# A change to a kernel

A Trainium2 kernel in Tile. Each change is traced through the code before it is run; then its result is given, and at the end why.

## The inputs

From the reference program:

~~~python
kernel_name = 'mk_hybrid_d2_jaxref_r8_2f08df'
~~~

The reference program's inputs, by name, type and shape:

~~~text
L0_attn_a_hidden_states: float32 [1, 1024, 256]
L0_attn_a_Wq: float32 [256, 256]
L0_attn_a_bq: float32 [256]
L0_attn_a_Wk: float32 [256, 256]
L0_attn_a_bk: float32 [256]
L0_attn_a_Wv: float32 [256, 256]
L0_attn_a_bv: float32 [256]
L0_attn_a_Wo: float32 [256, 256]
L0_attn_a_bo: float32 [256]
L0_attn_a_truth_gate: float32 [1]
L0_attn_a_balance_gate: float32 [1]
L0_attn_a_order_gate: float32 [1]
L0_attn_a_justice_gate: float32 [1]
L0_attn_a_harmony_gate: float32 [1]
L0_attn_b_Wq: float32 [256, 192]
L0_attn_b_Wk: float32 [256, 192]
L0_attn_b_Wv: float32 [256, 384]
L0_attn_b_Wa: float32 [256, 6]
L0_attn_b_Wb: float32 [256, 6]
L0_attn_b_Wg: float32 [256, 384]
L0_attn_b_Wo: float32 [384, 256]
L0_attn_b_conv_wq: float32 [192, 4]
L0_attn_b_conv_wk: float32 [192, 4]
L0_attn_b_conv_wv: float32 [384, 4]
L0_attn_b_A_log: float32 [6]
L0_attn_b_dt_bias: float32 [6]
L0_attn_b_norm_weight: float32 [64]
L0_ffn_W_up: float32 [1024, 256]
L0_ffn_W_gate: float32 [1024, 256]
L0_ffn_W_down: float32 [256, 1024]
L1_attn_a_key: float32 [2, 256, 256]
L1_attn_a_value: float32 [2, 256, 256]
L1_attn_a_Wqkv: float32 [768, 256]
L1_attn_a_Wproj: float32 [256, 256]
L1_attn_a_bproj: float32 [256]
L1_attn_b_Wqd: float32 [256, 64]
L1_attn_b_Wqu: float32 [64, 256]
L1_attn_b_Wqr: float32 [64, 1024]
L1_attn_b_Wkvd: float32 [256, 64]
L1_attn_b_Wku: float32 [64, 256]
L1_attn_b_Wvu: float32 [64, 256]
L1_attn_b_Wkr: float32 [256, 64]
L1_attn_b_Wo: float32 [256, 256]
L1_ffn_gate_w: float32 [8, 256]
L1_ffn_w_up: float32 [704, 256]
L1_ffn_w_gate: float32 [704, 256]
L1_ffn_w_down: float32 [256, 704]
L1_ffn_up_A: float32 [8, 16, 256]
L1_ffn_up_B: float32 [8, 704, 16]
L1_ffn_gate_A: float32 [8, 16, 256]
L1_ffn_gate_B: float32 [8, 704, 16]
L1_ffn_down_A: float32 [8, 16, 704]
L1_ffn_down_B: float32 [8, 256, 16]
~~~

## The kernel

This version passes the check below. Parts that the changes do not touch are left out, as marked.

~~~python
from collections import deque
from contextlib import ExitStack
from functools import partial
import numpy as np
import concourse.bacc as bacc
import concourse.bass as bass
import concourse.tile as tile
from concourse import bass_isa, mybir
from concourse._compat import with_exitstack
from concourse.bass_utils import run_bass_kernel_spmd
F32 = mybir.dt.float32
AF = mybir.ActivationFunctionType
ALU = mybir.AluOpType
AX = mybir.AxisListType
PSUM = bass.MemoryType.PSUM
P = 128
S = 1024
D = 256
NT = S // P
KC = D // P
HALF = 512
NH = 16
RD, NOPE = 64, 16
DQK = RD + NOPE
DH, DK, DV = 6, 32, 64
FF = 1024
# ... lines 27 to 35 stand in the diff
    pe, dve, act, pool = nc.tensor, nc.vector, nc.scalar, nc.gpsimd
    const = ctx.enter_context(tc.tile_pool(name="const", bufs=1))
    xpool = ctx.enter_context(tc.tile_pool(name="x", bufs=1))
    def load(p, name, src, shape, eng=None):
        t = p.tile(shape, F32, tag=name, name=name)
        (eng or nc.sync).dma_start(out=t, in_=src)
        return t
    def rows(ap):
        return ap.rearrange("(k p) n -> p k n", p=P)
    def everywhere(p, name, n):
        return load(p, name, w[name].partition_broadcast(P), [P, n])
    copies = [0]
    def evacuate(dst, src):
        copies[0] += 1
        if copies[0] % 2:
            dve.tensor_copy(dst, src)
        else:
            act.copy(dst, src)
    x = xpool.tile([P, NT, D], F32, tag="x", name="x")
    for i in range(NT):
        nc.sync.dma_start(out=x[:, i, :], in_=w["x"][i * P : (i + 1) * P, :])
    sq = load(const, "squares", w["squares"].rearrange("n p m -> p n m"), [P, SPREAD + 4, P])
    ident = sq[:, IDENT, :]
    ones = const.tile([P, P], F32, tag="ones", name="ones")
# ... lines 60 to 63 left out
    norms = ctx.enter_context(tc.tile_pool(name="ln", bufs=2))
    HT = HALF // P
    class Norm:
        def __init__(self):
            self.xT = xpool.tile([P, KC, S], F32, tag="xT", name="xT", bufs=2)
            self.left = [self.steps(hf) for hf in range(2)]
        def steps(self, hf):
            tiles = range(hf * HT, (hf + 1) * HT)
            mv = norms.tile([P, HT, 2], F32, tag="mv", name="mv")
            for n, i in enumerate(tiles):
                st = norms.tile([P, 6], F32, tag="st", name="st")
# ... lines 75 to 81 left out
            for n, i in enumerate(tiles):
                xn = norms.tile([P, D], F32, tag="xn", name="xn")
                dve.tensor_scalar(xn, x[:, i, :], mv[:, n, 0:1], rstd[:, n : n + 1], ALU.subtract, ALU.mult)
                pt = self.bank()[:, : KC * P].rearrange("p (k n) -> p k n", k=KC)
# ... lines 86 to 89 left out
        def step(self, hf, bank):
            self.bank = bank
            if self.left[hf] is not None and next(self.left[hf], self) is self:
                self.left[hf] = None
            return self.left[hf] is not None
        def need(self, hf, bank):
            while self.step(hf, bank):
                pass
    def mm(ps, pairs):
        for n, (a, b) in enumerate(pairs):
            pe.matmul(ps, lhsT=a, rhs=b, start=(n == 0), stop=(n == len(pairs) - 1))
    def project_T(pp, tag, wt, c0, n, srcs, use, bufs=2):
        for hf in range(2):
            ps = pp.tile([P, HALF], F32, tag=tag, name=tag, bufs=bufs)
            mm(
                ps[:n],
                [(wt[:, k, c0 : c0 + n], srcs[:, k, hf * HALF : (hf + 1) * HALF]) for k in range(KC)],
            )
            use(slice(hf * HALF, (hf + 1) * HALF), ps[:n])
    GH = 4
# ... lines 110 to 113 left out
        for u, (g, hf) in enumerate(UNITS):
# ... lines 115 to 122 left out
        maxima, weights, sums, turned = {}, {}, {}, {}
        O = {}
        chores = deque()
        def bank(name="ln"):
            return pp.tile([P, HALF], F32, tag="st", name=name, bufs=3)
# ... lines 128 to 223 left out
            raw = ap.tile([P, HALF], F32, tag="raw", name="raw", bufs=1)
# ... lines 225 to 303 left out
    def values(pp, V, i, pairs, bias=None):
        ps = pp.tile([P, HALF], F32, tag="st", name="pv", bufs=3)[:, :D]
        mm(ps, pairs)
        src = ps.rearrange("p (h d) -> p h d", d=16)
        if bias is None:
            evacuate(V[:, i, :, :16], src)
        else:
            dve.tensor_tensor(V[:, i, :, :16], src, bias.rearrange("p (h d) -> p h d", d=16), ALU.add)
# ... lines 312 to 314 left out
        ps = bank("po")[:, :D]
# ... lines 316 to 319 left out
        xT = norm.xT
# ... lines 321 to 324 left out
        def bank(name="ln"):
            return pp.tile([P, HALF], F32, tag="st", name=name, bufs=3)
# ... lines 327 to 350 left out
    def attn_a(wt, norm, after):
        with (
            tc.tile_pool(name="a1", bufs=1) as a1,
            tc.tile_pool(name="a2", bufs=2) as a2,
            tc.tile_pool(name="a_ps", bufs=2, space=PSUM) as pp,
# ... lines 356 to 374 left out
    def attn_c(wt, norm, after):
        with (
            tc.tile_pool(name="c1", bufs=1) as a1,
            tc.tile_pool(name="c2", bufs=2) as a2,
            tc.tile_pool(name="c_ps", bufs=2, space=PSUM, reuse_waits="tile") as pp,
# ... lines 380 to 386 left out
    def attn_d(wt, wo, free, norm, after):
        xT = norm.xT
        scale = float(DQK) ** -0.5
        with (
            tc.tile_pool(name="d1", bufs=1) as a1,
            tc.tile_pool(name="d_ps", bufs=2, space=PSUM, reuse_waits="tile") as pp,
        ):
            for hf in range(2):
                norm.need(hf, lambda: pp.tile([P, HALF], F32, tag="st", name="ln", bufs=3))
# ... lines 396 to 399 left out
            V = a1.tile([P, NT, NH, 32], F32, tag="V", name="V")
            blank_values(V)
            latents = ExitStack()
            a2 = latents.enter_context(tc.tile_pool(name="d2", bufs=2))
# ... lines 404 to 408 left out
                by = a2.tile([P, HALF], F32, tag="by", name="by")
# ... lines 410 to 418 left out
            def beside(out_a, out_b, wn, c0, a, b, cols):
                for r, dst, src in ((0, out_a, a), (RD, out_b, b)):
                    pe.matmul(
                        dst, lhsT=wt[wn][r : r + RD, c0 : c0 + P], rhs=src[r : r + RD, cols], start=True, stop=True
# ... lines 423 to 440 left out
            with tc.tile_pool(name="d3", bufs=2) as a2:
# ... lines 442 to 447 left out
        dve.tensor_reduce(part, wt, AX.X, ALU.add, apply_absolute_value=True)
# ... lines 449 to 458 left out
    def ffn(wt, norm, after):
        xT = norm.xT
        with (
            tc.tile_pool(name="f2", bufs=2, reuse_waits="tile") as f2,
            tc.tile_pool(name="f_ps", bufs=2, space=PSUM, reuse_waits="tile") as pp,
        ):
            def bank():
                return pp.tile([P, HALF], F32, tag="po", name="ln")
            norm.need(0, bank)
            for hf in range(2):
                cols = slice(hf * HALF, (hf + 1) * HALF)
                hT = f2.tile([P, FF // P, HALF], F32, tag="hT", name="hT")
                for e in range(FF // P):
                    pu = pp.tile([P, HALF], F32, tag="pu", name="pu")
                    pg = pp.tile([P, HALF], F32, tag="pg", name="pg")
                    for ps, wn in ((pu, "f_wu"), (pg, "f_wg")):
                        mm(ps, [(wt[wn][:, k, e * P : (e + 1) * P], xT[:, k, cols]) for k in range(KC)])
                    sl = f2.tile([P, HALF], F32, tag="sl", name="sl")
                    act.activation(sl, pu, AF.Silu)
                    dve.tensor_tensor(hT[:, e, :], sl, pg, ALU.mult)
                    if e >= 1:
                        (after if hf else norm).step(1 - hf, bank)
                for t in range(HALF // P):
                    i = hf * (HALF // P) + t
                    po = bank()[:, :D]
                    mm(po, [(hT[:, e, t * P : (t + 1) * P], wt["f_wd"][:, e, :]) for e in range(FF // P)])
                    dve.tensor_tensor(x[:, i, :], x[:, i, :], po, ALU.add)
# ... lines 486 to 744 stand in the diff
            tc.tile_pool(name="m1", bufs=1, reuse_waits="tile") as m1,
            tc.tile_pool(name="m2", bufs=2, reuse_waits="tile") as m2,
            tc.tile_pool(name="m_ps", bufs=3, space=PSUM, reuse_waits="tile") as pp,
        ):
            def bank(tag, name):
                return pp.tile([P, HALF], F32, tag=tag, name=name, bufs=2 if tag == "py" else 3)
            for hf in range(2):
                norm.need(hf, lambda: bank("py", "ln"))
            pairs = [(hf, e) for hf in range(2) for e in range(HIDC)]
            banks, z, hs, ld, tops_of = {}, {}, {}, {}, {}
            def part(n):
                hf, e = pairs[n]
                rows_ = min(P, HID - e * P)
                return hf, slice(hf * HALF, (hf + 1) * HALF), e, rows_, slice(e * P, e * P + rows_)
            def base(n):
                if n in banks or n >= len(pairs):
                    return
                hf, cols, e, r, es = part(n)
                banks[n] = bank("pu", "pu"), bank("pg", "pg")
                for ps, wn in zip(banks[n], ("m_up", "m_gate_w")):
                    for k in range(KC):
                        pe.matmul(ps[:r], lhsT=wt[wn][:, k, es], rhs=xT[:, k, cols], start=(k == 0), stop=False)
            masks = [m1.tile([P, S], F32, tag=f"mask{n}", name=f"mask{n}") for n in range(5)]
            pl = bank("py", "pl")[:, : NT * EXP].rearrange("p (c e) -> p c e", e=EXP)
# ... lines 769 to 772 left out
            with tc.tile_pool(name="m3", bufs=1) as m3:
                lg = m3.tile([P, NT, EXP], F32, tag="lg", name="lg")
                dve.tensor_copy(lg, pl)
                shape = [P, NT, EXP]
# ... lines 777 to 779 left out
                first = m3.tile([P, NT], F32, tag="first", name="first")
# ... lines 781 to 793 left out
                sums = m3.tile([P, 2], F32, tag="sums", name="sums")
# ... lines 795 to 798 left out
                pt = bank("py", "pt2")[:, :2]
# ... lines 800 to 808 left out
                for c in range(0, NT, 4):
                    pt = bank("py", "ptm")[: 4 * EXP]
# ... lines 811 to 832 left out
                    hs[hf] = m2.tile([P, HIDC, HALF], F32, tag="hs", name="hs")
# ... lines 834 to 859 left out
            def down(hf):
                for t in range(HALF // P):
                    i = hf * (HALF // P) + t
                    ts = slice(t * P, (t + 1) * P)
                    po = bank(("pu", "pg")[t % 2], "po")[:, :D]
# ... lines 865 to 902 left out
    def load_c(p):
        t = {n: load(p, n, rows(w[n]), [P, w[n].shape[0] // P, w[n].shape[1]]) for n in ("c_wq", "c_wk", "c_wv", "c_wo")}
        t["c_bo"] = everywhere(p, "c_bo", D)
        return t
    def load_d(p):
        t = {n: load(p, n, rows(w[n]), [P, w[n].shape[0] // P, w[n].shape[1]]) for n in ("d_wqd", "d_wkvd", "d_wkr")}
        for n in ("d_wqr", "d_wn", "d_wvu", "cos", "sin"):
            t[n] = load(p, n, w[n], list(w[n].shape))
        return t
    def load_m(p):
        t = {
            n: load(p, n, rows(w[n]), [P, w[n].shape[0] // P, w[n].shape[1]], pool)
            for n in ("m_gate", "m_up", "m_gate_w", "m_down", "m_up_A", "m_gate_A", "m_down_A")
        }
        for n in ("m_up_B", "m_gate_B", "m_down_B", "m_order", "m_spread"):
            t[n] = load(p, n, w[n], list(w[n].shape), pool)
        return t
    def load_f(p):
        t = {}
        with (
            tc.tile_pool(name="f_raw", bufs=2) as rp,
            tc.tile_pool(name="f_tot", bufs=1, space=PSUM) as pp,
        ):
            for n in ("f_wu", "f_wg", "f_wd"):
                k, m = w[n].shape[0] // P, w[n].shape[1]
                raw = rp.tile([P, k, m], F32, tag="raw", name="raw")
                nc.sync.dma_start(out=raw, in_=rows(w[n]))
# ... lines 930 to 937 stand in the diff
            wa = load_a(pa)
            wf = load_f(w0)
            wb = load_b(w0)
            n_f = Norm()
            attn_a(wa, n_a, n_f)
        n_b = Norm()
# ... lines 944 to 949 stand in the diff
        wm = load_m(w1)
        wo = load(w1, "d_wo", rows(w["d_wo"]), [P, NH // GH, D])
        n_m = Norm()
        attn_c(wc, n_c, n_m)
        right.close()
        wd = load_d(right.enter_context(tc.tile_pool(name="w_d", bufs=1, side="right")))
        n_d = Norm()
        moe(wm, n_m, n_d)
        n_m = Norm()
        attn_d(wd, wo, right.close, n_d, n_m)
        moe(wm, n_m, None)
    for i in range(NT):
# ... lines 962 to 971 stand in the diff
    cos, sin = np.tile(np.cos(ang), (1, 2)).T, np.tile(np.sin(ang), (1, 2)).T
    sin = np.concatenate([-sin[: RD // 2], sin[RD // 2 :]])
    kind, expert, rank = np.arange(4 * EXP)[:, None] // EXP, np.arange(4 * EXP)[:, None] % EXP, c // RANK
    one, two = ((kind == j) & (expert == rank) for j in range(2))
    every = rank == rank
    spread = [one, two, 1.0 * two - one, (kind == 2) & every, (kind == 3) & every]
    c32 = {
        "m_spread": np.stack([np.asarray(s, np.float32) for s in spread], 1),
        "squares": np.stack([np.asarray(s, np.float32) for s in squares]),
        "cos": np.tile(cos, (2, 1)),
        "sin": np.tile(sin, (2, 1)),
        "extra": (np.arange(P) % 32 == 16)[:, None],
        "m_order": np.tile(np.arange(EXP, 0, -1), (P, 1)),
    }
    return {k: np.ascontiguousarray(v, dtype=np.float32) for k, v in c32.items()}
def _layouts(i):
    i = {k: np.asarray(v) for k, v in i.items()}
    def pad_heads(wt):
        return np.pad(wt.reshape(-1, NH, 16), ((0, 0), (0, 0), (0, 16))).reshape(-1, NH * 32)
    a, b, c, d, m = "L0_attn_a_", "L0_attn_b_", "L1_attn_a_", "L1_attn_b_", "L1_ffn_"
    w = {"x": i[a + "hidden_states"].reshape(S, D)}
    for n in "qk":
        w["a_w" + n] = pad_heads(i[a + "W" + n].T)
        w["a_b" + n] = pad_heads(i[a + "b" + n][None]).reshape(4, P).T
# ... lines 996 to 1005 left out
    cq, ck, cv = (qkv[:, n].reshape(NH * 16, D).T for n in range(3))
# ... lines 1007 to 1041 left out
~~~

## The check

Each version is built for the chip and then run in the instruction-level simulator with its race detector on. The run must end, and the outputs must be finite and agree with the reference within bounds. A version can fail by a data race, a semaphore race, a deadlock, NaN or inf, wrong values, a read of memory that it has not written, or a refusal by the build. The simulator fills memory that was never written with NaN and refuses most reads of bytes that still belong to an earlier tile. Tile gives a tile its slot at its first write; tiles of one tag take their slots in the order in which the code first writes them, while other ready work may be reordered; a deadlock over slots is found when the kernel is built. The race detector takes semaphore waits and drains, with what follows from them, as order. Queue order serves between TensorE's matmuls and transposes, except in the row-tile case below; on another engine it does not order a compute instruction's write after an earlier compute instruction's read, whatever the distance. It also counts as data races, when nothing orders them, two engines on one PSUM bank and 32-partition quadrant, reads included; two matmuls from different row tiles of one tiling mode into one bank and quadrant; and two Pool instructions in which different Q7 cores both read or both write the same 16 partitions, the cores being counted from each operand's start partition. A wait on an engine's compute instruction covers its earlier compute instructions. Most reads of SBUF or PSUM bytes last written under another tensor's name are refused, padding included.

## Change 1, to the kernel above

~~~diff
--- before.py
+++ after.py
@@ -27,9 +27,7 @@
 HID, EXP, RANK = 704, 8, 16
 HIDC = 6
 NEG = -1.0e30
-IDENT, LE, GT, CAUSAL, SUMS, OFF1T, OFF2 = range(7)
-SPREAD = OFF2 + 6
-LEVELS = (2, 4, 8, 16, 32, 64)
+IDENT, LE, GT, CAUSAL, SUMS, SPREAD = range(6)
 @with_exitstack
 def hybrid_kernel(ctx: ExitStack, tc: tile.TileContext, w: dict, out: bass.AP):
     nc = tc.nc
@@ -486,259 +484,416 @@
     def attn_b(wt, norm, after):
         xT = norm.xT
         GRP = 3
-        with tc.tile_pool(name="b1", bufs=1) as b1:
-            with tc.tile_pool(name="n_ps", bufs=2, space=PSUM, reuse_waits="tile") as pp:
+        HC = NT // 2
+        BL = 32
+        NB = P // BL
+        ROWS = GRP * DK
+        with (
+            tc.tile_pool(name="b1", bufs=1) as b1,
+            tc.tile_pool(name="b2", bufs=2) as b2,
+            tc.tile_pool(name="b_ps", bufs=5, space=PSUM, reuse_waits="tile") as pp,
+            tc.tile_pool(name="b_dram", bufs=1, space=bass.MemoryType.DRAM) as dp,
+        ):
+            def bank(name="u"):
+                return pp.tile([P, HALF], F32, tag="u", name=name)
+            def small(name, p=b1):
+                return p.tile([P, NT, DH], F32, tag=name, name=name)
+            qk = b1.tile([P, NT, 2 * DH, DK], F32, tag="qk", name="qk")
+            vb = b1.tile([P, NT, DH, DV], F32, tag="vb", name="vb")
+            heads4 = b1.tile([P, NB], F32, tag="heads4", name="heads4")
+            pool.memset(heads4, 0.0)
+            for n in range(NB):
+                pool.memset(heads4[n * BL : (n + 1) * BL, n : n + 1], 1.0)
+            own = b1.tile([ROWS, 2, GRP, DV], F32, tag="own", name="own")
+            pool.memset(own, 0.0)
+            for n in range(GRP):
+                pool.memset(own[n * DK : (n + 1) * DK, :, n, :], 1.0)
+            ck = b1.tile([P, NT, 4, DH], F32, tag="ck", name="ck")
+            cq = b1.tile([P, NT, 2, DH], F32, tag="cq", name="cq")
+            beta, g = small("beta"), small("g")
+            eT = b1.tile([ROWS, NT, 2], F32, tag="eT", name="eT")
+            le6 = sq[:, LE : LE + 1, :].to_broadcast([P, DH, P])
+            def decays(gb, ss, p):
+                eR, eG = small("eR", p), small("eG", p)
+                act.activation(beta, gb[:, :, DH:], AF.Sigmoid)
+                av, ea, u, ln, sp, t1 = (small(n, p) for n in ("av", "ea", "u", "ln", "sp", "t1"))
+                dve.tensor_tensor(
+                    av, gb[:, :, :DH], wt["b_dt_bias"][:, None, :].to_broadcast([P, NT, DH]), ALU.add
+                )
+                act.activation(ea, av, AF.Abs)
+                act.activation(ea, ea, AF.Exp, scale=-1.0)
+                dve.tensor_scalar(u, ea, 1.0, None, ALU.add)
+                act.activation(ln, u, AF.Ln)
+                dve.tensor_scalar(u, u, -1.0, None, ALU.add)
+                dve.tensor_scalar(t1, u, 0.0, None, ALU.is_equal)
+                dve.tensor_tensor(u, u, t1, ALU.add)
+                dve.reciprocal(u, u)
+                dve.tensor_tensor(u, u, ea, ALU.mult)
+                dve.tensor_tensor(ln, ln, u, ALU.mult)
+                dve.tensor_tensor(t1, t1, ea, ALU.mult)
+                dve.tensor_tensor(ln, ln, t1, ALU.add)
+                dve.scalar_tensor_tensor(sp, av, 0.0, ln, ALU.max, ALU.add)
+                ea_log = p.tile([P, DH], F32, tag="ea_log", name="ea_log")
+                act.activation(ea_log, wt["b_A_log"], AF.Exp)
+                dve.scalar_tensor_tensor(
+                    g, sp, -1.0, ea_log[:, None, :].to_broadcast([P, NT, DH]), ALU.mult, ALU.mult
+                )
+                gf = g.rearrange("p c h -> p (c h)")
+                for dst, lhsT in ((eG, sq[:, LE, :]), (eR, sq[:, GT, :])):
+                    ps = bank("pe")[:, : NT * DH]
+                    pe.matmul(ps, lhsT=lhsT, rhs=gf, start=True, stop=True)
+                    act.activation(dst.rearrange("p c h -> p (c h)"), ps, AF.Exp)
+                ps = bank("pe")[:ROWS, : NT * 2]
+                for n in range(GRP):
+                    pe.matmul(
+                        ps[n * DK : (n + 1) * DK],
+                        lhsT=ones[:, :DK],
+                        rhs=g.rearrange("p c (g h) -> p c g h", h=GRP)[:, :, :, n],
+                        start=True,
+                        stop=True,
+                    )
+                act.activation(eT.rearrange("p c g -> p (c g)"), ps, AF.Exp)
+                act.activation(ss, ss, AF.Sqrt)
+                dve.reciprocal(ss, ss)
+                dve.tensor_scalar(cq[:, :, 0, :], ss[:, :, :DH], float(DK) ** -0.5, None, ALU.mult)
+                dve.tensor_tensor(cq[:, :, 1, :], cq[:, :, 0, :], eG, ALU.mult)
+                dve.tensor_copy(ck[:, :, 0, :], ss[:, :, DH:])
+                dve.tensor_tensor(ck[:, :, 1, :], ss[:, :, DH:], beta, ALU.mult)
+                dve.tensor_tensor(ck[:, :, 2, :], ss[:, :, DH:], eR, ALU.mult)
+                dve.scalar_tensor_tensor(ck[:, :, 3, :], ck[:, :, 1, :], -1.0, eG, ALU.mult, ALU.mult)
+            def channels(cv, j, pn):
+                raw = cv.tile([P, 3 + S], F32, tag="raw", name="raw")
+                pool.memset(raw[:, 0:3], 0.0)
                 for hf in range(2):
-                    norm.need(hf, lambda: pp.tile([P, HALF], F32, tag="ln", name="ln"))
-            gb = b1.tile([P, NT, 2 * DH], F32, tag="gb", name="gb")
-            with tc.tile_pool(name="g_ps", bufs=1, space=PSUM) as pp:
-                pg = pp.tile([P, NT, 2 * DH], F32, tag="pg", name="pg")
+                    ps = bank("pj")
+                    cols = slice(hf * HALF, (hf + 1) * HALF)
+                    mm(ps, [(wt["b_wqkv"][:, k, j * P : (j + 1) * P], xT[:, k, cols]) for k in range(KC)])
+                    act.copy(raw[:, 3 + cols.start : 3 + cols.stop], ps)
+                yield
+                acc = cv.tile([P, S], F32, tag="acc", name="acc")
+                dve.tensor_scalar(acc, raw[:, 0:S], wt["b_conv"][:, j, 0:1], None, ALU.mult)
+                for i in range(1, 4):
+                    dve.scalar_tensor_tensor(
+                        acc, raw[:, i : i + S], wt["b_conv"][:, j, i : i + 1], acc, ALU.mult, ALU.add
+                    )
+                yield
+                act.activation(acc, acc, AF.Silu)
+                if pn is not None:
+                    act.activation(raw[:, :S], acc, AF.Square)
+                dst = (qk if j < 3 else vb).rearrange("p c h d -> p c (h d)")
+                for c in range(0, NT, 4):
+                    pt = bank("pt").rearrange("p (i n) -> p i n", i=4)
+                    for i in range(4):
+                        pe.transpose(pt[:, i, :], acc[:, (c + i) * P : (c + i + 1) * P], ident)
+                    evacuate(dst[:, c : c + 4, (j % 3) * P : (j % 3 + 1) * P], pt)
+                    yield
+                if pn is not None:
+                    for c in range(NT):
+                        pe.matmul(
+                            pn[:, c, j * NB : (j + 1) * NB],
+                            lhsT=raw[:, c * P : (c + 1) * P],
+                            rhs=heads4,
+                            start=True,
+                            stop=True,
+                        )
+                    yield
+            am, qGT, kB = {}, {}, {}
+            dA = [dp.tile([HC * NB * DH, BL * BL], F32, tag=f"dA{n}", name=f"dA{n}") for n in range(2)]
+            dX = [dp.tile([HC * NB * DH, BL * BL], F32, tag=f"dX{n}", name=f"dX{n}") for n in range(2)]
+            dXT = [dp.tile([HC * NB * DH, BL * BL], F32, tag=f"dXT{n}", name=f"dXT{n}") for n in range(2)]
+            def blocks(d, c, b):
+                r = ((c % HC) * NB + b) * DH
+                return d[c // HC][r : r + DH].rearrange("h (i j) -> i h j", i=BL)
+            def two_of(eng, p, name, c, n):
+                t = p.tile([P, 2, DH, DK], F32, tag=name, name=name)
+                eng.tensor_tensor(
+                    t,
+                    qk[:, c, None, DH:, :].to_broadcast([P, 2, DH, DK]),
+                    ck[:, c, n : n + 2, :, None].to_broadcast([P, 2, DH, DK]),
+                    ALU.mult,
+                )
+                return t
+            def prepare(c):
+                kA = two_of(dve, b2, "kA", c, 0)
+                qA = b2.tile([P, 2, DH, DK], F32, tag="qA", name="qA")
+                pool.tensor_tensor(
+                    qA,
+                    qk[:, c, None, :DH, :].to_broadcast([P, 2, DH, DK]),
+                    cq[:, c, :, :, None].to_broadcast([P, 2, DH, DK]),
+                    ALU.mult,
+                )
+                gm = b2.tile([P, DH, P], F32, tag="gm", name="gm")
+                pool.tensor_tensor(gm, le6, g[:, c, :, None].to_broadcast([P, DH, P]), ALU.mult)
+                yield
+                dT = b2.tile([P, DH, P], F32, tag="dT", name="dT")
+                for h0 in range(0, DH, GRP):
+                    pd = bank("pd")[:, : GRP * P].rearrange("p (h n) -> p h n", h=GRP)
+                    pe.matmul(pd, lhsT=sq[:, GT, :], rhs=gm[:, h0 : h0 + GRP, :], start=True, stop=True)
+                    act.activation(dT[:, h0 : h0 + GRP, :], pd, AF.Exp)
+                pool.tensor_tensor(dT, dT, le6, ALU.mult)
+                yield
+                kqT = b2.tile([ROWS, 2, 3, P], F32, tag="kqT", name="kqT")
+                qGT[c] = b2.tile([ROWS, 2, P], F32, tag="qGT", name="qGT", bufs=NT)
+                for n in range(2):
+                    hs = slice(n * GRP, (n + 1) * GRP)
+                    pt = bank("pt")[:ROWS].rearrange("p (i n) -> p i n", i=4)
+                    for i, src in enumerate((kA[:, 0, hs], kA[:, 1, hs], qA[:, 0, hs], qA[:, 1, hs])):
+                        pe.transpose(pt[:, i, :], src.rearrange("p h d -> p (h d)"), ident)
+                    act.copy(kqT[:, n], pt[:, :3, :])
+                    act.copy(qGT[c][:, n], pt[:, 3, :])
+                    yield
+                am[c] = b2.tile([P, DH, 2, P], F32, tag="am", name="am", bufs=NT - 1)
+                for n in range(2):
+                    made = []
+                    for i in range(GRP):
+                        r = slice(i * DK, (i + 1) * DK)
+                        pk = bank("pk")[:, : 2 * P].rearrange("p (i n) -> p i n", i=2)
+                        pe.matmul(pk, lhsT=kqT[r, n, 0, :], rhs=kqT[r, n, 1:, :], start=True, stop=True)
+                        made.append(pk)
+                    for i, pk in enumerate(made):
+                        h = n * GRP + i
+                        dve.tensor_tensor(
+                            am[c][:, h], pk, dT[:, h : h + 1, :].to_broadcast([P, 2, P]), ALU.mult
+                        )
+                    yield
+                for b in range(NB):
+                    r = slice(b * BL, (b + 1) * BL)
+                    nc.sync.dma_start(out=blocks(dA, c, b), in_=am[c][r, :, 0, r])
+                yield
+            xi, xiT = {}, {}
+            def invert(hf, p):
+                n = HC * NB * DH
+                A = p.tile([n, BL, BL], F32, tag="A", name="A", bufs=1)
+                nc.sync.dma_start(out=A.rearrange("p i j -> p (i j)"), in_=dA[hf])
+                X = pp.tile([P, BL, BL], F32, tag="X", name="X", bufs=1)[:n]
+                dve.memset(X, 0.0)
+                dve.memset(X.rearrange("p i j -> p (i j)")[:, 0 :: BL + 1], 1.0)
+                yield
+                for j in range(BL - 1):
+                    m, k = BL - 1 - j, j + 1
+                    by = p.tile([n, BL * BL // 4], F32, tag="by", name="by", bufs=1)[:, : m * k]
+                    by = by.rearrange("p (i j) -> p i j", i=m)
+                    dve.tensor_tensor(
+                        by,
+                        X[:, j : j + 1, :k].to_broadcast([n, m, k]),
+                        A[:, j, k:, None].to_broadcast([n, m, k]),
+                        ALU.mult,
+                    )
+                    dve.tensor_tensor(X[:, k:, :k], X[:, k:, :k], by, ALU.subtract)
+                    yield
+                for dst, src, copy in ((dX, X, act.copy), (dXT, X.rearrange("p i j -> p j i"), dve.tensor_copy)):
+                    flat = p.tile([n, BL, BL], F32, tag="A", name="flat", bufs=1)
+                    copy(flat, src)
+                    nc.sync.dma_start(out=dst[hf], in_=flat.rearrange("p i j -> p (i j)"))
+                yield
+                for c in range(hf * HC, (hf + 1) * HC):
+                    xi[c], xiT[c] = still[c % HC]
+                    for b in range(NB):
+                        r = slice(b * BL, (b + 1) * BL)
+                        nc.sync.dma_start(out=xiT[c][r, :, r], in_=blocks(dXT, c, b))
+                        if b < 3:
+                            cols = r if b < 2 else slice(0, BL)
+                            nc.sync.dma_start(out=xi[c][r, :, cols], in_=blocks(dX, c, b))
+                    yield
+            pds, wT = {}, {}
+            def complete(c, p):
+                a, x_, xt = am[c], xi[c], xiT[c]
+                lo, hi = slice(0, BL), slice(BL, 2 * BL)
+                kB[c] = two_of(pool, p, "kB", c, 2)
+                def at(m, half):
+                    return slice((2 * m + half) * BL, (2 * m + half + 1) * BL)
+                ps = bank("py")[:, : DH * BL].rearrange("p (h n) -> p h n", h=DH)
+                for m in range(2):
+                    for h in range(DH):
+                        pe.matmul(
+                            ps[at(m, 1), h, :], lhsT=a[at(m, 0), h, 0, at(m, 1)], rhs=x_[at(m, 0), h, lo],
+                            start=True, stop=True,
+                        )
+                y = p.tile([P, DH, BL], F32, tag="y", name="y")
+                act.copy(y[at(0, 1)], ps[at(0, 1)])
+                act.copy(y[at(1, 1)], ps[at(1, 1)])
+                yield
+                px = bank("px")[:, : DH * BL].rearrange("p (h n) -> p h n", h=DH)
+                for h in range(DH):
+                    pe.matmul(px[hi, h, :], lhsT=xt[hi, h, hi], rhs=y[hi, h, :], start=True, stop=True)
+                dve.tensor_scalar(x_[hi, :, lo], px[hi], -1.0, None, ALU.mult)
+                pz = bank("pz")[:, : DH * BL].rearrange("p (h n) -> p h n", h=DH)
+                for m in range(2):
+                    for h in range(DH):
+                        pe.matmul(
+                            pz[at(m, 0), h, :], lhsT=y[at(m, 1), h, :], rhs=xt[at(m, 1), h, at(m, 1)],
+                            start=True, stop=True,
+                        )
+                for m in range(2):
+                    dve.tensor_scalar(xt[at(m, 0), :, at(m, 1)], pz[at(m, 0)], -1.0, None, ALU.mult)
+                yield
+                up, dn = slice(0, 2 * BL), slice(2 * BL, 4 * BL)
+                ps = bank("py")[:, : DH * 2 * BL].rearrange("p (h n) -> p h n", h=DH)
+                for h in range(DH):
+                    pe.matmul(ps[dn, h, :], lhsT=a[up, h, 0, dn], rhs=x_[up, h, :], start=True, stop=True)
+                y = p.tile([P, DH, 2 * BL], F32, tag="y2", name="y2")
+                act.copy(y[dn], ps[dn])
+                yield
+                pz = bank("pz")[:, : DH * 2 * BL].rearrange("p (h n) -> p h n", h=DH)
+                for h in range(DH):
+                    pe.matmul(pz[up, h, :], lhsT=y[dn, h, :], rhs=xt[dn, h, dn], start=True, stop=True)
+                dve.tensor_scalar(xt[up, :, dn], pz[up], -1.0, None, ALU.mult)
+                yield
+                pds[c] = pp.tile([P, DH, DV], F32, tag="pd", name="pd", bufs=1)
+                for h in range(DH):
+                    pe.matmul(
+                        pds[c][:, h, :], lhsT=xt[:, h, :], rhs=vb[:, c, h, :],
+                        start=(h == 0), stop=(c == 0 and h == DH - 1),
+                    )
+                if c:
+                    pw = bank("pw")[:ROWS, : 2 * P].rearrange("p (g n) -> p g n", g=2)
+                    for h in range(DH):
+                        r = slice(h % GRP * DK, (h % GRP + 1) * DK)
+                        pe.matmul(
+                            pw[r, h // GRP, :], lhsT=kB[c][:, 1, h, :], rhs=xt[:, h, :], start=True, stop=True
+                        )
+                    wT[c] = p.tile([ROWS, 2, P], F32, tag="wT", name="wT")
+                    act.copy(wT[c], pw)
+                yield
+            states, done = [None], []
+            def chain(c, p):
+                state = states[-1]
+                pd = pds.pop(c)
+                if c:
+                    for n in range(2):
+                        pe.matmul(
+                            pd[:, n * GRP : (n + 1) * GRP, :].rearrange("p h d -> p (h d)"),
+                            lhsT=wT[c][:, n, :], rhs=state[:, n].rearrange("p h d -> p (h d)"),
+                            start=False, stop=(n == 1),
+                        )
+                de = p.tile([P, DH, DV], F32, tag="de", name="de")
+                act.copy(de, pd)
+                yield
+                if c + 1 < NT:
+                    ps = bank("ps")[:ROWS, : 2 * GRP * DV].rearrange("p (g h d) -> p g h d", g=2, h=GRP)
+                    for n in range(2):
+                        pe.matmul(
+                            ps[:, n].rearrange("p h d -> p (h d)"),
+                            lhsT=kB[c][:, 0, n * GRP : (n + 1) * GRP, :].rearrange("p h d -> p (h d)"),
+                            rhs=de[:, n * GRP : (n + 1) * GRP, :].rearrange("p h d -> p (h d)"),
+                            start=True,
+                            stop=True,
+                        )
+                    new = p.tile([ROWS, 2, GRP, DV], F32, tag="state", name="state")
+                    states.append(new)
+                    dve.tensor_tensor(new, ps, own, ALU.mult)
+                    if c:
+                        for n in range(2):
+                            dve.scalar_tensor_tensor(
+                                new[:, n], state[:, n], eT[:, c, n : n + 1], new[:, n], ALU.mult, ALU.add
+                            )
+                    yield
+                po = bank("po")[:, : DH * DV].rearrange("p (h d) -> p h d", h=DH)
+                for h in range(DH):
+                    pe.matmul(
+                        po[:, h, :], lhsT=am[c][:, h, 1, :], rhs=de[:, h, :],
+                        start=(h == 0), stop=(c == 0 and h == DH - 1),
+                    )
+                if c:
+                    for n in range(2):
+                        pe.matmul(
+                            po[:, n * GRP : (n + 1) * GRP, :].rearrange("p h d -> p (h d)"),
+                            lhsT=qGT[c][:, n, :], rhs=state[:, n].rearrange("p h d -> p (h d)"),
+                            start=False, stop=(n == 1),
+                        )
+                evacuate(vb[:, c], po)
+                done.append(c)
+                yield
+            def in_turn(*steps):
+                steps = list(steps)
+                while steps:
+                    steps = [s for s in steps if next(s, steps) is not steps]
+                    yield
+            def one_by_one(*steps):
+                for s in steps:
+                    yield from s
+            def run(*steps):
+                for _ in in_turn(*steps):
+                    pass
+            with tc.tile_pool(name="cv", bufs=2) as cv:
+                for hf in range(2):
+                    norm.need(hf, bank)
+                pg = bank("pg")[:, : NT * 2 * DH].rearrange("p (c n) -> p c n", c=NT)
                 for i in range(NT):
                     mm(pg[:, i, :], [(xT[:, k, i * P : (i + 1) * P], wt["b_wab"][:, k, :]) for k in range(KC)])
+                gb = cv.tile([P, NT, 2 * DH], F32, tag="gb", name="gb", bufs=1)
                 evacuate(gb, pg)
-            def small(name):
-                return b1.tile([P, NT, DH], F32, tag=name, name=name)
-            beta = small("beta")
-            act.activation(beta, gb[:, :, DH:], AF.Sigmoid)
-            av, ea, u, ln, sp, t1 = (small(n) for n in ("av", "ea", "u", "ln", "sp", "t1"))
-            dve.tensor_tensor(
-                av, gb[:, :, :DH], wt["b_dt_bias"][:, None, :].to_broadcast([P, NT, DH]), ALU.add
-            )
-            act.activation(ea, av, AF.Abs)
-            act.activation(ea, ea, AF.Exp, scale=-1.0)
-            dve.tensor_scalar(u, ea, 1.0, None, ALU.add)
-            act.activation(ln, u, AF.Ln)
-            dve.tensor_scalar(u, u, -1.0, None, ALU.add)
-            dve.tensor_scalar(t1, u, 0.0, None, ALU.is_equal)
-            dve.tensor_tensor(u, u, t1, ALU.add)
-            dve.reciprocal(u, u)
-            dve.tensor_tensor(u, u, ea, ALU.mult)
-            dve.tensor_tensor(ln, ln, u, ALU.mult)
-            dve.tensor_tensor(t1, t1, ea, ALU.mult)
-            dve.tensor_tensor(ln, ln, t1, ALU.add)
-            dve.scalar_tensor_tensor(sp, av, 0.0, ln, ALU.max, ALU.add)
-            ea_log = b1.tile([P, DH], F32, tag="ea_log", name="ea_log")
-            act.activation(ea_log, wt["b_A_log"], AF.Exp)
-            g = small("g")
-            dve.scalar_tensor_tensor(
-                g, sp, -1.0, ea_log[:, None, :].to_broadcast([P, NT, DH]), ALU.mult, ALU.mult
-            )
-            gf = g.rearrange("p c h -> p (c h)")
-            eG, eR, bG = small("eG"), small("eR"), small("bG")
-            eT = b1.tile([DK, NT, DH], F32, tag="eT", name="eT")
-            with tc.tile_pool(name="d_ps", bufs=1, space=PSUM) as pp:
-                for dst, lhsT, n in ((eG, sq[:, LE, :], P), (eR, sq[:, GT, :], P), (eT, ones[:, :DK], DK)):
-                    ps = pp.tile([P, NT * DH], F32, tag="ps", name="ps")
-                    pe.matmul(ps[:n], lhsT=lhsT, rhs=gf, start=True, stop=True)
-                    act.activation(dst.rearrange("p c h -> p (c h)"), ps[:n], AF.Exp)
-            dve.tensor_tensor(bG, beta, eG, ALU.mult)
-            qk = b1.tile([P, NT, 2 * DH, DK], F32, tag="qk", name="qk")
-            vb = b1.tile([P, NT, DH, DV], F32, tag="vb", name="vb")
-            with (
-                tc.tile_pool(name="cv", bufs=2) as cv,
-                tc.tile_pool(name="cv_ps", bufs=2, space=PSUM) as pp,
-            ):
-                for j in range(6):
-                    raw = cv.tile([P, 3 + S], F32, tag="raw", name="raw")
-                    pool.memset(raw[:, 0:3], 0.0)
-                    project_T(
-                        pp, "pj", wt["b_wqkv"], j * P, P, xT,
-                        lambda cols, ps: act.copy(raw[:, 3 + cols.start : 3 + cols.stop], ps),
-                    )
-                    acc = cv.tile([P, S], F32, tag="acc", name="acc")
-                    dve.tensor_scalar(acc, raw[:, 0:S], wt["b_conv"][:, j, 0:1], None, ALU.mult)
-                    for i in range(1, 4):
-                        dve.scalar_tensor_tensor(
-                            acc, raw[:, i : i + S], wt["b_conv"][:, j, i : i + 1], acc, ALU.mult, ALU.add
+                pn = pp.tile([P, NT, 2 * DH], F32, tag="pd", name="pn", bufs=1)
+                first, second, third = (channels(cv, j, pn) for j in range(3))
+                run(one_by_one(first, third), second)
+                ss = cv.tile([P, NT, 2 * DH], F32, tag="ss", name="ss", bufs=1)
+                dve.tensor_copy(ss, pn)
+                decays(gb, ss, cv)
+                def values():
+                    for j in range(3, 6):
+                        yield from channels(cv, j, None)
+                    for c in range(NT):
+                        pool.tensor_tensor(
+                            vb[:, c], vb[:, c], beta[:, c, :, None].to_broadcast([P, DH, DV]), ALU.mult
                         )
-                    act.activation(acc, acc, AF.Silu)
-                    dst = (qk if j < 3 else vb).rearrange("p c h d -> p c (h d)")
-                    for c in range(0, NT, 4):
-                        pt = pp.tile([P, 4, P], F32, tag="pt", name="pt")
-                        for i in range(4):
-                            pe.transpose(pt[:, i, :], acc[:, (c + i) * P : (c + i + 1) * P], ident)
-                        evacuate(dst[:, c : c + 4, (j % 3) * P : (j % 3 + 1) * P], pt)
-            ss = b1.tile([P, NT, 2 * DH], F32, tag="ss", name="ss")
-            with tc.tile_pool(name="sqp", bufs=1) as sp_:
-                s2 = sp_.tile([P, NT, 2 * DH, DK], F32, tag="s2", name="s2")
-                pool.tensor_tensor(s2, qk, qk, ALU.mult)
-                dve.reduce_sum(ss, s2, axis=AX.X)
-            act.activation(ss, ss, AF.Sqrt)
-            dve.reciprocal(ss, ss)
-            dve.tensor_scalar(ss[:, :, :DH], ss[:, :, :DH], float(DK) ** -0.5, None, ALU.mult)
-            def scaled(dst, src, by, n):
-                for c in range(NT):
-                    (dve, pool)[c % 2].tensor_tensor(
-                        dst[:, c], src[:, c], by[:, c, :, None].to_broadcast([P, by.shape[2], n]), ALU.mult
-                    )
-            scaled(qk, qk, ss, DK)
-            kn = qk[:, :, DH:, :]
-            scaled(vb, vb, beta, DV)
-            o = b1.tile([P, NT, DH, DV], F32, tag="o", name="o")
-            st = b1.tile([DK, DH, DV], F32, tag="st", name="st")
-            le3 = sq[:, LE : LE + 1, :].to_broadcast([P, GRP, P])
-            id3 = sq[:, IDENT : IDENT + 1, :].to_broadcast([P, GRP, P])
-            with (
-                tc.tile_pool(name="b2", bufs=2) as b2,
-                tc.tile_pool(name="u_ps", bufs=6, space=PSUM) as up,
-                tc.tile_pool(name="q_ps", bufs=2, space=PSUM) as qp,
-            ):
-                def bank():
-                    return up.tile([P, GRP, P], F32, tag="u", name="u_ps", padded_shape=[P, 4, P])
-                def group(c, h0, made):
-                    hs = range(GRP)
-                    kb = b2.tile([P, GRP, DK], F32, tag="kb", name="kb")
-                    pool.tensor_tensor(
-                        kb,
-                        kn[:, c, h0 : h0 + GRP, :],
-                        beta[:, c, h0 : h0 + GRP, None].to_broadcast([P, GRP, DK]),
-                        ALU.mult,
-                    )
-                    gm = b2.tile([P, GRP, P], F32, tag="gm", name="gm")
-                    pool.tensor_tensor(
-                        gm, le3, g[:, c, h0 : h0 + GRP, None].to_broadcast([P, GRP, P]), ALU.mult
-                    )
-                    yield
-                    pd = bank()
-                    pe.matmul(pd, lhsT=sq[:, GT, :], rhs=gm, start=True, stop=True)
-                    dT = b2.tile([P, GRP, P], F32, tag="dT", name="dT")
-                    act.activation(dT, pd, AF.Exp)
-                    pool.tensor_tensor(dT, dT, le3, ALU.mult)
-                    yield
-                    kqT = b2.tile([DK, GRP, 3, P], F32, tag="kqT", name="kqT", bufs=4)
-                    am = b2.tile([P, GRP, 2, P], F32, tag="am", name="am", bufs=4)
-                    for h in hs:
-                        pt = bank()
-                        for n, src in enumerate((kn[:, c, h0 + h, :], kb[:, h, :], qk[:, c, h0 + h, :])):
-                            pe.transpose(pt[:DK, n, :], src, ident)
-                        evacuate(kqT[:, h], pt[:DK])
+                run(in_turn(prepare(0), prepare(1)), values())
+            with tc.tile_pool(name="b3", bufs=2) as b3:
+                still = [
+                    (
+                        b3.tile([P, DH, 2 * BL], F32, tag=f"xi{n}", name=f"xi{n}", bufs=1),
+                        b3.tile([P, DH, P], F32, tag=f"xiT{n}", name=f"xiT{n}", bufs=1),
+                    )
+                    for n in range(HC)
+                ]
+                for pair in still:
+                    for t in pair:
+                        pool.memset(t, 0.0)
+                run(prepare(2), prepare(3))
+                run(invert(0, b3), one_by_one(in_turn(prepare(4), prepare(5))))
+                def turns(c0, c1):
+                    for c in range(c0, c1 + 1):
+                        todo = []
+                        if c < c1:
+                            todo.append(complete(c, b3))
+                        if c > c0:
+                            todo.append(chain(c - 1, b3))
+                        yield from in_turn(*todo)
+                def until_one_is_done():
+                    while not done:
                         yield
-                    for h in hs:
-                        pk = bank()
-                        pe.matmul(pk[:, :2, :], lhsT=kqT[:, h, 0, :], rhs=kqT[:, h, 1:, :], start=True, stop=True)
-                        dve.tensor_tensor(
-                            am[:, h], pk[:, :2, :], dT[:, h : h + 1, :].to_broadcast([P, 2, P]), ALU.mult
-                        )
-                        yield
-                    xi = b2.tile([P, GRP, P], F32, tag="xi", name="xi")
-                    xiT = b2.tile([P, GRP, P], F32, tag="xiT", name="xiT", bufs=4)
-                    off1 = sq[:, OFF1T : OFF1T + 1, :].to_broadcast([P, GRP, P])
-                    pool.tensor_tensor(xiT, am[:, :, 0, :], off1, ALU.mult)
-                    dve.tensor_tensor(xiT, id3, xiT, ALU.subtract)
-                    yield
-                    pt = bank()
-                    for h in hs:
-                        pe.transpose(pt[:, h, :], xiT[:, h, :], ident)
-                    act.copy(xi, pt)
-                    yield
-                    for n, b in enumerate(LEVELS):
-                        ps = bank()
-                        for h in hs:
-                            pe.matmul(ps[:, h, :], lhsT=am[:, h, 0, :], rhs=xi[:, h, :], start=True, stop=True)
-                        y = b2.tile([P, GRP, P], F32, tag="y", name="y", bufs=4)
-                        off = sq[:, OFF2 + n : OFF2 + n + 1, :].to_broadcast([P, GRP, P])
-                        dve.tensor_tensor(y, ps, off, ALU.mult)
-                        yield
-                        if n + 1 < len(LEVELS):
-                            py = bank()
-                            for h in hs:
-                                pe.matmul(py[:, h, :], lhsT=xiT[:, h, :], rhs=y[:, h, :], start=True, stop=True)
-                            dve.tensor_tensor(xi, xi, py, ALU.subtract)
-                        pz = bank()
-                        for h in hs:
-                            pe.matmul(pz[:, h, :], lhsT=y[:, h, :], rhs=xiT[:, h, :], start=True, stop=True)
-                        dve.tensor_tensor(xiT, xiT, pz, ALU.subtract)
-                        yield
-                    made[c, h0] = kqT, am, xiT
-                def chunk(c, made):
-                    heads = [(h, *made[c, h // GRP * GRP], h % GRP) for h in range(DH)]
-                    def seq(n):
-                        return qp.tile([P, DH, DV], F32, tag="q", name="q_ps")[:n]
-                    def by(t):
-                        return t[:, c, :, None].to_broadcast([t.shape[0], DH, DV])
-                    kd = b2.tile([P, DH, DK], F32, tag="kd", name="kd")
-                    pool.tensor_tensor(
-                        kd, kn[:, c], eR[:, c, :, None].to_broadcast([P, DH, DK]), ALU.mult
-                    )
-                    r = vb[:, c]
-                    if c:
-                        pk = seq(P)
-                        for h, kqT, am, xiT, j in heads:
-                            pe.matmul(pk[:, h, :], lhsT=kqT[:, j, 0, :], rhs=st[:, h, :], start=True, stop=True)
-                        r = b2.tile([P, DH, DV], F32, tag="r", name="r")
-                        dve.tensor_tensor(r, pk, by(bG), ALU.mult)
-                        dve.tensor_tensor(r, vb[:, c], r, ALU.subtract)
-                        yield
-                        pq = seq(P)
-                        for h, kqT, am, xiT, j in heads:
-                            pe.matmul(pq[:, h, :], lhsT=kqT[:, j, 2, :], rhs=st[:, h, :], start=True, stop=True)
-                        dve.tensor_tensor(o[:, c], pq, by(eG), ALU.mult)
-                        pool.tensor_tensor(st, st, by(eT), ALU.mult)
-                        yield
-                    pd = seq(P)
-                    for h, kqT, am, xiT, j in heads:
-                        pe.matmul(pd[:, h, :], lhsT=xiT[:, j, :], rhs=r[:, h, :], start=True, stop=True)
-                    de = b2.tile([P, DH, DV], F32, tag="de", name="de")
-                    act.copy(de, pd)
-                    yield
-                    ps = seq(DK)
-                    for h in range(DH):
-                        pe.matmul(ps[:, h, :], lhsT=kd[:, h, :], rhs=de[:, h, :], start=True, stop=True)
-                    if c:
-                        dve.tensor_tensor(st, st, ps, ALU.add)
-                    else:
-                        dve.tensor_copy(st, ps)
-                    yield
-                    po = seq(P)
-                    for h, kqT, am, xiT, j in heads:
-                        pe.matmul(po[:, h, :], lhsT=am[:, j, 1, :], rhs=de[:, h, :], start=True, stop=True)
-                    if c:
-                        dve.tensor_tensor(o[:, c], o[:, c], po, ALU.add)
-                    else:
-                        act.copy(o[:, c], po)
-                    yield
-                def in_turn(*steps):
-                    steps = list(steps)
-                    while steps:
-                        steps = [s for s in steps if next(s, steps) is not steps]
-                made = {}
-                for c in range(NT + 1):
-                    todo = [group(c, h0, made) for h0 in range(0, DH, GRP)] if c < NT else []
-                    in_turn(*todo, *([chunk(c - 1, made)] if c else []))
+                run(one_by_one(prepare(6), until_one_is_done(), prepare(7), invert(1, b3)), turns(0, HC))
+                run(turns(HC, NT))
             ro = small("ro")
             with tc.tile_pool(name="sqo", bufs=1) as sp_:
                 s2 = sp_.tile([P, NT, DH, DV], F32, tag="s2", name="s2")
-                pool.tensor_tensor(s2, o, o, ALU.mult)
+                pool.tensor_tensor(s2, vb, vb, ALU.mult)
                 dve.reduce_sum(ro, s2, axis=AX.X)
             act.activation(ro, ro, AF.Sqrt, bias=eps, scale=1.0 / DV)
             dve.reciprocal(ro, ro)
-            with (
-                tc.tile_pool(name="b3", bufs=2) as b3,
-                tc.tile_pool(name="o_ps", bufs=2, space=PSUM) as pp,
-            ):
+            with tc.tile_pool(name="b4", bufs=2) as b3:
                 for c in range(NT):
-                    pg = pp.tile([P, DH, DV], F32, tag="pg", name="pg")
+                    pg = bank("pg")[:, : DH * DV].rearrange("p (h d) -> p h d", h=DH)
                     mm(pg, [(xT[:, k, c * P : (c + 1) * P], wt["b_wg"][:, k, :]) for k in range(KC)])
                     gt = b3.tile([P, DH, DV], F32, tag="gt", name="gt")
                     act.activation(gt, pg, AF.Silu)
                     dve.tensor_tensor(
-                        o[:, c], o[:, c], ro[:, c, :, None].to_broadcast([P, DH, DV]), ALU.mult
+                        vb[:, c], vb[:, c], ro[:, c, :, None].to_broadcast([P, DH, DV]), ALU.mult
                     )
                     pool.tensor_tensor(
                         gt, gt, wt["b_norm"][:, None, :].to_broadcast([P, DH, DV]), ALU.mult
                     )
-                    dve.tensor_tensor(gt, o[:, c], gt, ALU.mult)
-                    pt = pp.tile([P, 3, P], F32, tag="pt", name="pt")
+                    dve.tensor_tensor(gt, vb[:, c], gt, ALU.mult)
+                    pt = bank("pt")[:, : 3 * P].rearrange("p (i n) -> p i n", i=3)
                     flat = gt.rearrange("p h d -> p (h d)")
                     for k in range(3):
                         pe.transpose(pt[:, k, :], flat[:, k * P : (k + 1) * P], ident)
                     oT = b3.tile([P, 3, P], F32, tag="oT", name="oT")
                     evacuate(oT, pt)
-                    ps = pp.tile([P, D], F32, tag="ps", name="ps")
+                    ps = bank("pw")[:, :D]
                     mm(ps, [(oT[:, k, :], wt["b_wo"][:, k, :]) for k in range(3)])
                     dve.tensor_tensor(x[:, c, :], x[:, c, :], ps, ALU.add)
                     if c >= HT:
-                        after.step(0, lambda: pp.tile([P, HALF], F32, tag="ln", name="ln"))
+                        after.step(0, bank)
     def moe(wt, norm, after):
         xT = norm.xT
         with (
@@ -930,8 +1085,6 @@
                 t[n] = p.tile([P, k, m], F32, tag=n, name=n)
                 ternary(rp, pp, raw.rearrange("p k n -> p (k n)"), t[n].rearrange("p k n -> p (k n)"))
         return t
-    right = ExitStack()
-    wc = load_c(right.enter_context(tc.tile_pool(name="w_c", bufs=1, side="right")))
     n_a = Norm()
     with tc.tile_pool(name="w_0", bufs=1) as w0:
         with tc.tile_pool(name="w_a", bufs=1) as pa:
@@ -944,6 +1097,8 @@
         ffn(wf, n_f, n_b)
         n_f = Norm()
         attn_b(wb, n_b, n_f)
+        right = ExitStack()
+        wc = load_c(right.enter_context(tc.tile_pool(name="w_c", bufs=1, side="right")))
         n_c = Norm()
         ffn(wf, n_f, n_c)
     with tc.tile_pool(name="w_1", bufs=1) as w1:
@@ -962,10 +1117,8 @@
         nc.sync.dma_start(out=out[i * P : (i + 1) * P, :], in_=x[:, i, :])
 def _constants():
     r, c = np.arange(P)[:, None], np.arange(P)[None, :]
-    def off(b):
-        return (r // (2 * b) == c // (2 * b)) & ((r // b) % 2 == 1) & ((c // b) % 2 == 0)
     sums = r == c // 32 * 32 + 16
-    squares = [r == c, r <= c, r > c, np.where(c <= r, 0.0, NEG), sums, off(1).T, *map(off, LEVELS)]
+    squares = [r == c, r <= c, r > c, np.where(c <= r, 0.0, NEG), sums]
     squares += [r == 4 * t + c // 32 for t in range(4)]
     freqs = 1.0 / 10000.0 ** (np.arange(0, RD, 2, dtype=np.float32) / RD)
     ang = np.outer(np.arange(S, dtype=np.float32), freqs)
~~~

### Trace

1. The diff by hunk.
 - Constants: `IDENT..SPREAD = range(6)`, `LEVELS` gone.
 - `attn_b` rewritten: one PSUM pool (`u` x5, `pd` x1, `X` x1), SBUF pools `b1`, `b2`, `cv`, `b3`, `b4`, DRAM tiles `dA`, `dX`, `dXT`; 32-block inversion in `invert`, merging in `complete`, recurrence in `chain`.
 - `right` and `load_c` move after `attn_b`.
 - `_constants` drops the `off` masks.

2. Constants. `squares` now has 5 masks plus 4 spreads, 9 in all. `SPREAD` is 5 and the load shape is `SPREAD + 4` = 9. Indices agree.

3. PSUM space. `u` takes 5 banks, `pd` 1 (384 fp32 = 1536 B), `X` is 32*32*4 = 4096 B, 2 banks. The sum is 8 of 8. No `bank()` tile lives across a yield; the most held together is three `pk`, below five. `X` is touched only by VectorE and ScalarE, so the one-bank matmul rule does not concern it.

4. SBUF space, per partition.
 - Outside: sq 4608, ones 512, x 8192, xT 16384, ln about 2240: 31936.
 - `w_0`: f weights 24576, b weights about 12784. Running 69296.
 - `b1`: qk 12288, vb 12288, own 1536, ck 768, cq 384, others about 700. Running about 97200.
 - `b2`: kA 3072, qA 3072, gm 6144, dT 6144, kqT 6144, qGT 8192, am 7*6144 = 43008: 75776. Running about 173000.
 - `cv`: about 20500, giving 193500.
 - `b3`: xi 6144, xiT 12288, A 4096, by 1024, kB 3072, y 1536, y2 3072, wT 2048, de 3072, state 3072: 39424. Total about 212400.
 The Trainium skill's SBUF page gives about 208 KiB usable, 212992 B. The margin is some 500 B, and a few small constants lie in left-out lines. It fits on the printed figures, narrowly. `w_c` is no longer live here, which is what makes room.

5. Norm sums. `heads4` marks 32 partitions per column; `pn[:, c, j*4:(j+1)*4]` for j = 0..2 covers 12 columns. `raw[:, :S]` holds the squares of `acc` before its use as lhsT. `pn` is read into `ss` before `pds[0]` takes the `pd` slot.

6. Pool memsets at offsets: `own[n*DK:...]` and `heads4[n*BL:...]` follow a full memset. Cores counted from the start partition differ for starts 32 and up. Could this race? Each offset write overlaps its own tile's full memset, so Tile sees a write-after-write there and orders that pair with a semaphore. Residual risk only.

7. `decays`. The three `ps[n*DK:...]` matmuls have 16 output columns against an 8x2 rhs; the old code likewise put a 2-D `b_wg` rhs into a 3-D `pg`, so the count is what matters. Column tiles 0, 32, 64 with full K; eT rows n*32 match state rows.

8. `prepare`. kqT rows 0:32, 32:64, 64:96 are three row tiles; would they meet in one bank? Each `pk` calls `bank("pk")` afresh, three separate banks, and slot reuse waits for the VectorE read. The am element [i, j] is k_i.(kβ)_j under i <= j, thus A transposed.

9. `invert`. Rows are 4*4*6 = 96; c = 0..3 are all traced before `invert(0)`, 4..7 before `invert(1)`. j = 0: m = 31, k = 1, by 31. j = 15: 16*16 = 256, equal to the buffer 1024/4. j = 30: m = 1, k = 31. Update X[k:, :k] -= A[j, k:] * X[j, :k] is forward substitution; the diagonal of A is unused. The memset slice `0 :: 33` hits 0, 33, ..., 1023, 32 entries. Each op has only one PSUM tensor input. ScalarE and VectorE both read X at the end: could they collide? Both `flat` tiles share tag `A`, bufs=1, so the second copy waits for the first flat's DMA, which waits for the ScalarE copy. That closes it.

10. `complete`. First level: m = 0 uses rows 0:32 into quadrant 1, m = 1 rows 64:96 into quadrant 3; `pz` uses rows 32:64 into quadrant 0 and 96:128 into quadrant 2. Different row tiles never share a quadrant in one bank. y is read only at quadrants 1 and 3, both written. x_[0:32, :, 32:64] is needed as zero in `x_[up]`: the pool memset writes it and nothing else does. X33 sits in columns 0:32 of rows 64:96, as `cols` says. Products give -X22 A21 X11 and its transpose.

11. Reuse of `still` by chunks 4..7. `turns(0, 4)` takes about 28 rounds. The other stream needs 7, waits until round 9, takes 7 more, then 33 before its first xi DMA, about round 49. So complete(3) is traced before the overwrite; Tile orders DMA after those reads. Lower blocks of xiT stay zero; upper blocks are rewritten before use.

12. am slots. 7 slots, 8 chunks; am[7] is written after `done` holds chunk 0, that is, after `po` of chain(0). No slot cycle.

13. Accumulation in `pds[c]` and `po`. `start` only at h == 0 clears the bank's bits; h = 1..5 overwrite; the state matmuls with start=False add. The Trainium skill's PSUM page allows that idiom for disjoint columns. `pd` bufs=1: chain(c-1) copies de in round 1, complete(c) takes `pd` in round 5. chain(0) lacks wT and skips it; chain(7) makes no state. State bufs=2 holds old and new.

14. DRAM round trip: `blocks` yields [32, 6, 32] on both sides, with the partition in dim 0 on SBUF. dXT is read after its full write, a dependency tracked on the DRAM tile.

15. Tail. `vb[:, c]` becomes the output after complete(c) has read it; `ro` and the gate read it afterwards. `right` is defined before `load_d`'s use of it.

16. Weighing. No certain fault appears. The riskiest points are the SBUF margin of about 500 B and X's two-bank PSUM tile; the riskiest new access is the DMA into `still`, closed by the round count and the same-tile dependency. A pass is forecast.

Verdict before the run: it passes the check (chance of passing: 77 in 100).

### Result

The version passed the check. It also gave the right result on a Trainium2 chip.

## Why change 1 passed

A near version deadlocked:

~~~text
DeadlockException: Deadlock detected!
Tile X_3978 (needed by I-3979, InstMemset from kernel.py::669) is waiting for a slot of tag 'X' (without tag= or offset=, a tile's tag is its name) of pool 'b_ps' (bufs=1); all of that tag's slots are held by X_3401.
Tile kqT_3127 (needed by I-3134, InstTensorCopy from kernel.py::642) is waiting for a slot of tag 'kqT' (without tag= or offset=, a tile's tag is its name) of pool 'b2' (bufs=1); all of that tag's slots are held by kqT_3118.
[cut]
~~~

From that version to this one:

~~~diff
--- before.py
+++ after.py
@@ -623,5 +623,5 @@
                     ALU.mult,
                 )
-                gm = b2.tile([P, DH, P], F32, tag="gm", name="gm", bufs=1)
+                gm = b2.tile([P, DH, P], F32, tag="gm", name="gm")
                 pool.tensor_tensor(gm, le6, g[:, c, :, None].to_broadcast([P, DH, P]), ALU.mult)
                 yield
@@ -633,5 +633,5 @@
                 pool.tensor_tensor(dT, dT, le6, ALU.mult)
                 yield
-                kqT = b2.tile([ROWS, 2, 3, P], F32, tag="kqT", name="kqT", bufs=1)
+                kqT = b2.tile([ROWS, 2, 3, P], F32, tag="kqT", name="kqT")
                 qGT[c] = b2.tile([ROWS, 2, P], F32, tag="qGT", name="qGT", bufs=NT)
                 for n in range(2):
@@ -672,5 +672,5 @@
                 for j in range(BL - 1):
                     m, k = BL - 1 - j, j + 1
-                    by = p.tile([n, BL * BL // 4], F32, tag="by", name="by")[:, : m * k]
+                    by = p.tile([n, BL * BL // 4], F32, tag="by", name="by", bufs=1)[:, : m * k]
                     by = by.rearrange("p (i j) -> p i j", i=m)
                     dve.tensor_tensor(
@@ -683,5 +683,5 @@
                     yield
                 for dst, src, copy in ((dX, X, act.copy), (dXT, X.rearrange("p i j -> p j i"), dve.tensor_copy)):
-                    flat = p.tile([n, BL, BL], F32, tag="flat", name="flat", bufs=1)
+                    flat = p.tile([n, BL, BL], F32, tag="A", name="flat", bufs=1)
                     copy(flat, src)
                     nc.sync.dma_start(out=dst[hf], in_=flat.rearrange("p i j -> p (i j)"))
~~~

The place most easily broken is `kqT`. `in_turn(prepare(0), prepare(1))` interleaves two chunks, and each `kqT` is written and read across several yields. The deciding rule is given with the check: tiles of one tag are first written in code order. A slot is freed only after the last access to its tile.

With `bufs=1`, the second chunk's `kqT` waits for the first's last reads, the `pk` matmuls of n = 1. The second chunk's `pk` tiles of n = 0 are traced before those. They share tag `u` and need the second `kqT`. The first chunk's later `pk` tiles cannot take slots ahead of them, so the wait closes on itself.

The message shows `kqT_3127` waiting on `kqT_3118`. The part of the cycle through `u` is likely, since the message is cut. `X_3978` waiting on `X_3401` fits as a consequence: the first inversion loads `dA[hf]`, which needs the stalled chunks' `am`.

The line that keeps it right is `kqT = b2.tile([ROWS, 2, 3, P], F32, tag="kqT", name="kqT")`, with two slots from the pool for at most two interleaved chunks. `prepare(6)` and `prepare(7)` run one after the other. Smaller `by` and the shared tag `A` give back 5120 B against 6144 B added.

The trace in hindsight. The forecast was right. Step 12 came closest to the decisive risk, but tested slots only for `am`; the interleaved lifetimes of `kqT` were never traced, so the pass was forecast without closing the near version's fault. Step 3's count of `u` slots and step 9's order on tag `A` hold. Step 4 recounts to about 212416 B against about 208 KiB, with small constants in left-out lines; the build settles that doubt. The pass also settles step 6's residual doubt on the Pool memsets and step 16's on the two-bank `X`. Step 11 recounts to 28 rounds, with the first overwrite at about round 50.

To carry over. When generators that each hold a tile across yields are interleaved, check that every such tag has a slot for each generator running at once, and follow the shared PSUM tag's first-write order for a cycle back to that slot.
